# A change to a kernel

A Trainium2 kernel in Tile for eight cores. Each change is traced through the code before it is run; then its result is given, and at the end why.

## The inputs

The reference program's inputs, by name, type and shape, before any split over the cores:

~~~text
x: bfloat16 [128, 128, 256]
adj: bfloat16 [128, 128, 128]
L0_gnn_w_se: bfloat16 [3, 256]
L0_gnn_b_se: bfloat16 [3]
L0_gnn_conv1_w: bfloat16 [256, 256, 1]
L0_gnn_bn1_g: bfloat16 [256]
L0_gnn_bn1_b: bfloat16 [256]
L0_gnn_bn1_m: bfloat16 [256]
L0_gnn_bn1_v: bfloat16 [256]
L0_gnn_conv2_w: bfloat16 [256, 256, 17]
L0_gnn_bn2_g: bfloat16 [256]
L0_gnn_bn2_b: bfloat16 [256]
L0_gnn_bn2_m: bfloat16 [256]
L0_gnn_bn2_v: bfloat16 [256]
L0_gnn_w_msg: bfloat16 [256, 256]
L0_gnn_b_msg: bfloat16 [256]
L0_gnn_w_ih: bfloat16 [768, 512]
L0_gnn_b_ih: bfloat16 [768]
L0_gnn_w_hh: bfloat16 [768, 256]
L0_gnn_b_hh: bfloat16 [768]
L1_gnn_W1: bfloat16 [5, 256, 512]
L1_gnn_b1: bfloat16 [5, 512]
L1_gnn_W2: bfloat16 [5, 512, 256]
L1_gnn_b2: bfloat16 [5, 256]
L1_gnn_fusion_w: bfloat16 [5]
~~~

## The kernel

This version passes the check below. Lines that stand in the diff are not repeated here, as marked.

~~~python
import numpy as np
import ml_dtypes
import concourse.bass as bass
import concourse.tile as tile
from concourse import mybir
from concourse.replica_groups import get_cc_xor_peer_info
BF = mybir.dt.bfloat16
F32 = mybir.dt.float32
ALU = mybir.AluOpType
ACT = mybir.ActivationFunctionType
AX = mybir.AxisListType
RG = [list(range(8))]
EPS = 1e-5
GROUPS = [list(range(25)), list(range(9)), [0, 9, 10, 11, 12, 13, 14],
          [6, 7, 8, 12, 13, 14], [3, 4, 5, 9, 10, 11]]
GN = [25, 9, 7, 6, 6]
GOFF = [0, 100, 136, 164, 188, 212]
NC_ = 212
def input_shard_spec():
    ax = ("core_a", "core_b", "hbm")
    return {"x": (ax, None, None), "adj": (ax, None, None)}
def _tables():
    t = {}
    t["ident"] = np.eye(128)
    sel = np.zeros((128, NC_))
    for g, idx in enumerate(GROUPS):
        for j in range(4):
            for i, n in enumerate(idx):
                sel[32 * j + n, GOFF[g] + j * GN[g] + i] = 1
    t["sel"] = sel
    pm = np.zeros((128, 5, 32))
    for g, idx in enumerate(GROUPS):
        for j in range(4):
            for n in idx:
                pm[32 * j + n, g, idx] = 1
    t["pmask"] = pm.reshape(128, 160)
    t["eye32"] = np.tile(np.eye(32), (4, 1))
    bm = np.zeros((128, 4))
    for j in range(4):
        bm[32 * j:32 * j + 32, j] = 1
    t["bmask"] = bm
    g1 = np.zeros((128, 112))
    gid = np.array([g for g in range(1, 5) for _ in range(4 * GN[g])])
    g1[:112] = (gid[:, None] == gid[None, :])
    for g in range(1, 5):
        g1[111 + g] = gid == g
    t["g1"] = g1
    ind = np.zeros((128, 5))
    ind[np.arange(112), gid] = 1
    t["ind"] = ind
    sc0 = np.zeros((128, 128))
    sc0[:100] = sel[:, :100].T
    sc1 = np.zeros((128, 128))
    sc1[:112] = sel[:, 100:].T
    t["scat0"] = sc0
    t["scat1"] = sc1
    t["ones"] = np.ones((128, 128))
    off, o = {}, 0
    for k, v in t.items():
        off[k] = (o, v.shape[1])
        o += v.shape[1]
    return np.concatenate(list(t.values()), 1).astype(ml_dtypes.bfloat16), off
def kernel(tc, ins, outs):
    nc = tc.nc
    x, adj, out = ins["x"], ins["adj"], outs[0]
    MM, TR = nc.tensor.matmul, nc.tensor.transpose
    tab_np, toff = _tables()
    tab_d = nc.inline_tensor(tab_np, name="consttab")
    import contextlib
    st = contextlib.ExitStack()
# ... lines 71 to 78 stand in the diff
            o, w = toff[k]
            return tab[:, o:o + w]
        ident = T("ident")
# ... lines 82 to 89 stand in the diff
            for j in range(4):
# ... lines 91 to 117 stand in the diff
        bse = P.tile([128, 3], BF, name="bse")
        nc.sync.dma_start(out=bse[:], in_=ins["L0_gnn_b_se"].rearrange("(o d) -> o d", o=1).broadcast_to([128, 3]))
        adj_n = N.tile([128, 8, 2, 128], BF, name="adj_n")
        nc.sync.dma_start(out=adj_n[:], in_=adj.rearrange("b n m -> (b n m)").rearrange("(q p r m) -> p q r m", p=128, r=2, m=128))
        whh_n = N.tile([128, 6, 256], BF, name="whh_n")
        nc.sync.dma_start(out=whh_n[:], in_=ins["L0_gnn_w_hh"].rearrange("(a p) i -> p a i", p=128))
        wih_n = N.tile([128, 6, 512], BF, name="wih_n")
        nc.sync.dma_start(out=wih_n[:], in_=ins["L0_gnn_w_ih"].rearrange("(a p) i -> p a i", p=128))
        adjP = P.tile([128, 4, 32], BF, name="adjP")
        ar = adj.rearrange("(j g) n m -> j n g m", g=4)
        for j in range(4):
            nc.sync.dma_start(out=adjP[32 * j:32 * j + 32], in_=ar[j, 0:32, :, 0:32])
        w1 = P.tile([128, 5, 2, 512], BF, name="w1")
        nc.sync.dma_start(out=w1[:], in_=ins["L1_gnn_W1"].rearrange("g (k p) e -> p g k e", p=128))
        w2 = P.tile([128, 5, 4, 256], BF, name="w2")
        nc.sync.dma_start(out=w2[:], in_=ins["L1_gnn_W2"].rearrange("g (k p) e -> p g k e", p=128))
        fw = P.tile([128, 5], BF, name="fw")
        nc.sync.dma_start(out=fw[:], in_=ins["L1_gnn_fusion_w"].rearrange("(o d) -> o d", o=1).broadcast_to([128, 5]))
        P1 = P.tile([128, 4, NC_], BF, name="P1")
        P2a = P.tile([128, 4, 100], BF, name="P2a")
        P2b = P.tile([128, 4, 112], BF, name="P2b")
        SA = P.tile([128, 4, 256], BF, name="SA")
        SB = P.tile([128, 4, 256], BF, name="SB")
        o_ones, o_g1 = toff["ones"][0], toff["g1"][0]
        b2d = ins["L1_gnn_b2"]
        nc.sync.dma_start(out=P2a[100:101], in_=tab_d[0:1, o_ones:o_ones + 100].unsqueeze(1).broadcast_to([1, 4, 100]))
        nc.sync.dma_start(out=P2b[112:116], in_=tab_d[112:116, o_g1:o_g1 + 112].unsqueeze(1).broadcast_to([4, 4, 112]))
        nc.sync.dma_start(out=SA[100:101], in_=b2d[0:1, :].unsqueeze(1).broadcast_to([1, 4, 256]))
        nc.sync.dma_start(out=SB[112:116], in_=b2d[1:5, :].unsqueeze(1).broadcast_to([4, 4, 256]))
# ... lines 147 to 193 stand in the diff
        brz = P.tile([128, 4], F32, name="brz")
        nc.vector.tensor_add(brz[:], vT[:, vro["L0_gnn_b_ih"]:vro["L0_gnn_b_ih"] + 4],
                             vT[:, vro["L0_gnn_b_hh"]:vro["L0_gnn_b_hh"] + 4])
# ... lines 197 to 215 stand in the diff
                evac(w[:, k0:k0 + kk, :], ps[:])
# ... lines 217 to 225 stand in the diff
                for k in range(2):
                    MM(ps[:], c1T[:, k, 128 * m:128 * m + 128], hT[:, k, 4 * q:4 * q + 4, :], start=k == 0, stop=k == 1)
# ... lines 228 to 235 stand in the diff
            MM(ps[:], ones[0:1, :], msgb[:], start=True, stop=False)
            for i in range(2):
                b = 2 * q + i
                for k in range(2):
                    MM(ps[:, i, :], hT[:, k, b, :], wmT[:, k, :], start=False, stop=(i == 1 and k == 1))
            nc.scalar.activation(out=msg[:, 2 * q:2 * q + 2, :], in_=ps[:], func=ACT.Relu)
        for b in range(16):
            for k in range(2):
# ... lines 244 to 255 stand in the diff
        nc.vector.tensor_mul(s2[:], AR[:, :, 0:3], AR[:, :, 0:3])
        sq = P.tile([128, 16], F32, name="sq")
        nc.vector.reduce_sum(out=sq[:], in_=s2[:], axis=AX.X)
        sqh = AR[:, :, 5]
        nc.vector.tensor_copy(sqh, sq[:])
        sql = P.tile([128, 16], F32, name="sql")
        nc.vector.tensor_sub(sql[:], sq[:], sqh)
        nc.vector.tensor_copy(AR[:, :, 6], sql[:])
# ... lines 264 to 270 stand in the diff
        nc.vector.tensor_copy(ALT[:], ps[:, 0])
        nc.vector.tensor_copy(ART[:], ps[:, 1])
        E = N.tile([128, 4, 4, 128], BF, name="E")
        for j in range(4):
            ps = pp.tile([128, 4, 128], F32, name="eps", tag="pp")
            sl = slice(32 * j, 32 * j + 32)
            for g in range(4):
                MM(ps[:, g, :], ALT[sl, g, :], ART[sl, g, :], start=True, stop=True, tile_position=(32 * j, 0))
# ... lines 279 to 285 stand in the diff
            for r in range(2):
                nc.vector.tensor_mul(
                    At[:, 8 * hf:8 * hf + 8, :].rearrange("p b (n r) -> p r b n", r=2)[:, r],
                    E[:, 2 * hf:2 * hf + 2].rearrange("p g j (n r) -> p r (g j) n", r=2)[:, r],
                    ps[:, :, r, :].rearrange("p q (b n) -> p q b n", b=2))
        nmpT = P.tile([128, 2, 16, 128], BF, name="nmpT")
        for k in range(2):
            for q in range(4):
                ps = pp.tile([128, 4, 128], F32, name="nps", tag="pp")
                for i in range(4):
# ... lines 296 to 310 stand in the diff
        nc.vector.tensor_tensor(out=adjE[:], in0=adjP[:], in1=T("eye32").unsqueeze(1).broadcast_to([128, 4, 32]), op=ALU.add)
        t5 = N.tile([128, 5, 4, 32], BF, name="t5")
        nc.vector.tensor_tensor(out=t5[:], in0=adjE[:].unsqueeze(1).broadcast_to([128, 5, 4, 32]),
                                in1=T("pmask").rearrange("p (a m) -> p a m", m=32).unsqueeze(2).broadcast_to([128, 5, 4, 32]),
                                op=ALU.mult)
        deg = N.tile([128, 20], F32, name="deg")
        nc.vector.reduce_sum(out=deg[:], in_=t5[:].rearrange("p a g m -> p (a g) m"), axis=AX.X)
        dz = N.tile([128, 20], F32, name="dz")
        nc.vector.tensor_scalar(out=dz[:], in0=deg[:], scalar1=0.0, scalar2=None, op0=ALU.is_equal)
        nc.vector.tensor_add(deg[:], deg[:], dz[:])
        dinv = N.tile([128, 20], F32, name="dinv")
        nc.gpsimd.tensor_tensor(out=dinv[:], in0=deg[:], in1=mhalf[:], op=ALU.pow)
        nc.vector.tensor_scalar(out=dz[:], in0=dz[:], scalar1=-1.0, scalar2=1.0, op0=ALU.mult, op1=ALU.add)
        nc.vector.tensor_mul(dinv[:], dinv[:], dz[:])
        Bn = N.tile([128, 20, 32], BF, name="Bn")
        nc.vector.tensor_tensor(out=Bn[:], in0=t5[:].rearrange("p a g m -> p (a g) m"),
                                in1=dinv[:].unsqueeze(2).broadcast_to([128, 20, 32]), op=ALU.mult)
        BD = N.tile([128, 20, 4, 32], BF, name="BD")
        for j in range(4):
            nc.vector.tensor_scalar(out=BD[:, :, j, :], in0=Bn[:], scalar1=T("bmask")[:, j:j + 1], scalar2=None, op0=ALU.mult)
        sel = T("sel")
        dv3 = dinv[:].rearrange("p (a g) -> p a g", g=4)
        for hf in range(2):
            ps = pp.tile([128, 2, 256], F32, name="p1ps", tag="pp")
            for i in range(2):
                for a in range(5):
                    MM(ps[:, i, GOFF[a]:GOFF[a + 1]], BD[:, 4 * a + 2 * hf + i, :, :], sel[:, GOFF[a]:GOFF[a + 1]],
                       start=True, stop=True)
            for a in range(5):
                w_ = GOFF[a + 1] - GOFF[a]
                nc.vector.tensor_tensor(out=P1[:, 2 * hf:2 * hf + 2, GOFF[a]:GOFF[a + 1]], in0=ps[:, :, GOFF[a]:GOFF[a + 1]],
                                        in1=dv3[:, a, 2 * hf:2 * hf + 2].unsqueeze(2).broadcast_to([128, 2, w_]), op=ALU.mult)
        ps = pp.tile([128, 4, 128], F32, name="p2ps", tag="pp")
        for g in range(4):
            MM(ps[0:100, g, 0:100], sel[:, 0:100], P1[:, g, 0:100], start=True, stop=True)
        nc.vector.tensor_copy(P2a[0:100], ps[0:100, :, 0:100])
        ps = pp.tile([128, 4, 128], F32, name="p3ps", tag="pp")
        for g in range(4):
            MM(ps[0:112, g, 0:112], sel[:, 100:212], P1[:, g, 100:212], start=True, stop=True)
        nc.vector.tensor_tensor(out=P2b[0:112], in0=ps[0:112, :, 0:112],
                                in1=T("g1")[0:112].unsqueeze(1).broadcast_to([112, 4, 112]), op=ALU.mult)
        fmx = P.tile([128, 1], F32, name="fmx")
        nc.vector.reduce_max(out=fmx[:], in_=fw[:], axis=AX.X)
        nfm = P.tile([128, 1], F32, name="nfm")
        nc.vector.tensor_scalar_mul(nfm[:], fmx[:], -1.0)
        fe = P.tile([128, 5], F32, name="fe")
        nc.scalar.activation(out=fe[:], in_=fw[:], func=ACT.Exp, bias=nfm[:, 0:1])
        fs = P.tile([128, 1], F32, name="fs")
        nc.vector.reduce_sum(out=fs[:], in_=fe[:], axis=AX.X)
        fr = P.tile([128, 1], F32, name="fr")
        nc.vector.reciprocal(fr[:], fs[:])
        nc.vector.tensor_scalar(out=fe[:], in0=fe[:], scalar1=fr[:, 0:1], scalar2=None, op0=ALU.mult)
        fi = P.tile([128, 5], F32, name="fi")
        nc.vector.tensor_mul(fi[:], fe[:], T("ind"))
# ... lines 365 to 410 stand in the diff
                   for k in range(2) for a in range(4)]
            if j1 != 2 and j0 != 2:
                q = (j1 - 1) + (j0 - 1) // 2
                ops += [(c2T[:, k, 16, 128 * m:128 * m + 128], c1p[:, k, :, q, 4:36]) for k in range(2)]
            for i, (l, r_) in enumerate(ops):
                MM(ps[:], l, r_, start=i == 0, stop=i == len(ops) - 1)
            return ps
        def wtile(nm):
            return CW.tile([128, 16, 32], F32, name=nm)
        hph = hT[:].rearrange("p k b (s f) -> p f k b s", f=4)
        xph = xcT[:].rearrange("p k b (s f) -> p f k b s", f=4)
        a22, v20, v21 = {}, {}, {}
        for m in range(2):
            ps = prod(2, 2, m)
            a22[m] = wtile(f"a22")
            nc.scalar.copy(a22[m][:], ps[:])
        for m in range(2):
            ps = prod(1, 2, m)
            v20[m] = wtile("v20")
            V.tensor_add(v20[m][:], ps[:], a22[m][:])
        for m in range(2):
            ps = prod(3, 2, m)
            v21[m] = wtile("v21")
            V.tensor_add(v21[m][:], ps[:], a22[m][:])
        for j0 in (1, 3):
            q0 = (j0 - 1) // 2
            us = {}
            for m in range(2):
                ps = prod(2, j0, m)
                for q1, v in ((0, v20), (1, v21)):
                    t = wtile(f"tt{q1}")
                    V.tensor_add(t[:], ps[:], v[m][:])
                    G.tensor_scalar(out=t[:], in0=t[:], scalar1=bsc[:, 2 + m:3 + m], scalar2=0.0, op0=ALU.mult, op1=ALU.add)
                    G.tensor_tensor(out=t[:], in0=t[:], in1=hph[:, 2 * q1 + q0, m], op=ALU.add)
                    us[q1, m] = t
            for j1 in (1, 3):
# ... lines 447 to 552 stand in the diff
                for em in range(4):
                    ps = pp.tile([128, 4, w_], F32, name="h1ps", tag="pp")
                    for k in range(2):
                        MM(ps[:], w1[:, a, k, 128 * em:128 * em + 128], hm[:, k, :, cs], start=k == 0, stop=k == 1)
                    bb = b1T[:, 4 * a + em:4 * a + em + 1]
                    if em % 2:
                        nc.scalar.activation(out=H1[:, em, :, cs], in_=ps[:], func=ACT.Relu, bias=bb)
# ... lines 560 to 566 stand in the diff
                for k in range(2):
                    ps = pp.tile([128, 4, w_], F32, name="s2ps", tag="pp")
# ... lines 569 to 577 stand in the diff
                evac(SA[0:100, g, :], ps[0:100, 0])
                evac(SB[0:112, g, :], ps[0:112, 1])
# ... lines 580 to 594 stand in the diff
~~~

## The check

Each version is built for the chip and then run in the instruction-level simulator with its race detector on. The run must end, and the outputs must be finite and agree with the reference within bounds. A version can fail by a data race, a semaphore race, a deadlock, NaN or inf, wrong values, a read of memory that it has not written, or a refusal by the build. The simulator fills memory that was never written with NaN and refuses most reads of bytes that still belong to an earlier tile. Tile gives a tile its slot at its first write; tiles of one tag take their slots in the order in which the code first writes them, while other ready work may be reordered; a deadlock over slots is found when the kernel is built. The race detector takes semaphore waits and drains, with what follows from them, as order. Queue order serves between TensorE's matmuls and transposes, except in the row-tile case below; on another engine it does not order a compute instruction's write after an earlier compute instruction's read, whatever the distance. It also counts as data races, when nothing orders them, two engines on one PSUM bank and 32-partition quadrant, reads included; two matmuls from different row tiles of one tiling mode into one bank and quadrant; and two Pool instructions in which different Q7 cores both read or both write the same 16 partitions, the cores being counted from each operand's start partition. A wait on an engine's compute instruction covers its earlier compute instructions. Most reads of SBUF or PSUM bytes last written under another tensor's name are refused, padding included.

## Change 1, to the kernel above

~~~diff
--- before.py
+++ after.py
@@ -71,8 +71,7 @@
     with st:
         P = st.enter_context(tc.sbuf_pool(name="persist", bufs=1))
         C_cm = tc.sbuf_pool(name="conv", bufs=1)
-        pp = st.enter_context(tc.psum_pool(name="pp", bufs=6))
-        tp = st.enter_context(tc.psum_pool(name="tp", bufs=2))
+        pp = tp = st.enter_context(tc.psum_pool(name="pp", bufs=8))
         tab = P.tile([128, tab_np.shape[1]], BF, name="tab")
         nc.sync.dma_start(out=tab[:, 0:128], in_=tab_d[:, 0:128])
         def T(k):
@@ -82,8 +81,8 @@
         C = C_cm.__enter__()
         nat_cm = tc.sbuf_pool(name="nat", bufs=1)
         N = nat_cm.__enter__()
-        c1_n = N.tile([128, 2, 256], BF, name="c1_n")
-        nc.scalar.dma_start(out=c1_n[:], in_=ins["L0_gnn_conv1_w"].rearrange("(a p) i k -> p a (i k)", p=128))
+        nat1_cm = tc.sbuf_pool(name="nat1", bufs=1)
+        N1 = nat1_cm.__enter__()
         xt = P.tile([128, 4, 4, 256], BF, name="xt")
         xr = x.rearrange("(j g) (c n) d -> j n (g c) d", g=4, n=32)
         for gh in range(2):
@@ -91,27 +90,31 @@
                 eng = nc.sync if j % 2 == 0 else nc.scalar
                 eng.dma_start(out=xt[32 * j:32 * j + 32, 2 * gh:2 * gh + 2].rearrange("p g c d -> p (g c) d"),
                               in_=xr[j, :, 8 * gh:8 * gh + 8])
-        vec = P.tile([64, 128], BF, name="vec")
-        nc.vector.memset(vec[:], 0.0)
-        vro = {}
+        c1_n = N1.tile([128, 2, 256], BF, name="c1_n")
+        nc.scalar.dma_start(out=c1_n[:], in_=ins["L0_gnn_conv1_w"].rearrange("(a p) i k -> p a (i k)", p=128))
+        c2_n = N1.tile([128, 2, 256, 17], BF, name="c2_n")
+        nc.scalar.dma_start(out=c2_n[:, 0], in_=ins["L0_gnn_conv2_w"][0:128])
+        nc.sync.dma_start(out=c2_n[:, 1], in_=ins["L0_gnn_conv2_w"][128:256])
+        vecA = P.tile([14, 128], BF, name="vecA")
+        vecB = P.tile([40, 128], BF, name="vecB")
+        vro, vlate = {}, []
         r = 0
-        for nm, pat in (("L0_gnn_bn1_g", 2), ("L0_gnn_bn1_b", 2), ("L0_gnn_bn1_m", 2), ("L0_gnn_bn1_v", 2),
-                        ("L0_gnn_bn2_g", 2), ("L0_gnn_bn2_b", 2), ("L0_gnn_bn2_m", 2), ("L0_gnn_bn2_v", 2),
-                        ("L0_gnn_b_ih", 6), ("L0_gnn_b_hh", 6)):
-            nc.gpsimd.dma_start(out=vec[r:r + pat, :], in_=ins[nm].rearrange("(a p) -> a p", p=128))
+        for nm, w_, pat in (("L0_gnn_bn1_g", 2, "(a p) -> a p"), ("L0_gnn_bn1_b", 2, "(a p) -> a p"),
+                            ("L0_gnn_bn1_m", 2, "(a p) -> a p"), ("L0_gnn_bn1_v", 2, "(a p) -> a p"),
+                            ("L0_gnn_w_se", 6, "s (k p) -> (s k) p"),
+                            ("L0_gnn_bn2_g", 2, "(a p) -> a p"), ("L0_gnn_bn2_b", 2, "(a p) -> a p"),
+                            ("L0_gnn_bn2_m", 2, "(a p) -> a p"), ("L0_gnn_bn2_v", 2, "(a p) -> a p"),
+                            ("L0_gnn_b_ih", 6, "(a p) -> a p"), ("L0_gnn_b_hh", 6, "(a p) -> a p"),
+                            ("L1_gnn_b1", 20, "g (m p) -> (g m) p")):
             vro[nm] = r
-            r += pat
-        nc.gpsimd.dma_start(out=vec[r:r + 6, :], in_=ins["L0_gnn_w_se"].rearrange("s (k p) -> (s k) p", p=128))
-        vro["w_se"] = r
-        r += 6
-        nc.gpsimd.dma_start(out=vec[r:r + 20, :], in_=ins["L1_gnn_b1"].rearrange("g (m p) -> (g m) p", p=128))
-        vro["b1"] = r
-        r += 20
-        wmsg_n = N.tile([128, 2, 256], BF, name="wmsg_n")
+            src = ins[nm].rearrange(pat, p=128)
+            if r < 14:
+                nc.gpsimd.dma_start(out=vecA[r:r + w_, :], in_=src)
+            else:
+                vlate.append((vecB[r - 14:r - 14 + w_, :], src))
+            r += w_
+        wmsg_n = N1.tile([128, 2, 256], BF, name="wmsg_n")
         nc.sync.dma_start(out=wmsg_n[:], in_=ins["L0_gnn_w_msg"].rearrange("(a p) i -> p a i", p=128))
-        c2_n = N.tile([128, 2, 256, 17], BF, name="c2_n")
-        for a in range(2):
-            nc.sync.dma_start(out=c2_n[:, a], in_=ins["L0_gnn_conv2_w"][128 * a:128 * a + 128])
         msgb = P.tile([1, 2, 256], BF, name="msgb")
         nc.sync.dma_start(out=msgb[:], in_=ins["L0_gnn_b_msg"].rearrange("(o i d) -> o i d", o=1, i=1).broadcast_to([1, 2, 256]))
         nc.sync.dma_start(out=tab[:, 128:], in_=tab_d[:, 128:])
@@ -147,47 +150,69 @@
         mhalf = P.tile([128, 20], F32, name="mhalf")
         nc.gpsimd.memset(mhalf[:], -0.5)
         def rsqrt_eps(dst, var, n, shape_tmp):
-            t = P.tile([128, n], F32, name=shape_tmp)
-            nc.gpsimd.tensor_scalar(out=t[:], in0=var, scalar1=EPS, scalar2=None, op0=ALU.add)
-            nc.gpsimd.tensor_tensor(out=dst, in0=t[:], in1=mhalf[:, 0:n], op=ALU.pow)
+            return nc.gpsimd.tensor_scalar(out=dst, in0=var, scalar1=EPS, scalar2=-0.5, op0=ALU.add, op1=ALU.pow)
+        c1p = C.tile([128, 2, 16, 4, 36], BF, name="c1p")
+        nc.vector.memset(c1p[:, :, :, :, 0:2], 0.0)
+        nc.vector.memset(c1p[:, :, :, :, 34:36], 0.0)
+        AL = N.tile([128, 16, 32], BF, name="AL")
+        AR = N.tile([128, 16, 32], BF, name="AR")
+        nc.vector.memset(AL[:], 0.0)
+        nc.vector.memset(AR[:], 0.0)
+        nc.vector.memset(AL[:, :, 5:7], -1.0)
+        nc.vector.memset(AR[:, :, 3:5], 1.0)
+        flip = [0]
+        def evac(dst, src):
+            flip[0] ^= 1
+            if flip[0]:
+                nc.vector.tensor_copy(dst, src)
+            else:
+                nc.scalar.copy(dst, src)
         hT = P.tile([128, 2, 16, 128], BF, name="hT")
         st6 = P.tile([128, 16, 6], F32, name="st6")
         mv = P.tile([128, 16, 2], F32, name="mv")
         rstd = P.tile([128, 16], F32, name="rstd")
-        xn = N.tile([128, 4, 4, 256], BF, name="xn")
+        nmr = P.tile([128, 16], F32, name="nmr")
+        xn = N1.tile([128, 4, 4, 256], BF, name="xn")
         hTv = hT[:].rearrange("p k (j g) (c n) -> p k g j c n", g=4, n=32)
         for g in range(4):
+            gs = slice(4 * g, 4 * g + 4)
             for c in range(4):
                 nc.vector.bn_stats(out=st6[:, 4 * g + c, :], in_=xt[:, g, c, :])
             for c in range(4):
                 nc.vector.bn_aggr(out=mv[:, 4 * g + c, :], in_=st6[:, 4 * g + c, :])
-            rsqrt_eps(rstd[:, 4 * g:4 * g + 4], mv[:, 4 * g:4 * g + 4, 1], 4, f"rt{g}")
+            last_pow = rsqrt_eps(rstd[:, gs], mv[:, gs, 1], 4, f"rt{g}")
+            nc.vector.scalar_tensor_tensor(out=nmr[:, gs], in0=mv[:, gs, 0], scalar=-1.0, in1=rstd[:, gs],
+                                           op0=ALU.mult, op1=ALU.mult)
             for c in range(4):
                 i = 4 * g + c
-                nc.vector.tensor_scalar(out=xn[:, g, c, :], in0=xt[:, g, c, :], scalar1=mv[:, i, 0:1],
-                                        scalar2=rstd[:, i:i + 1], op0=ALU.subtract, op1=ALU.mult)
-            ps = tp.tile([128, 2, 4, 128], BF, name="tps", tag="tp")
+                nc.scalar.activation(out=xn[:, g, c, :], in_=xt[:, g, c, :], func=ACT.Relu, bias=nmr[:, i:i + 1],
+                                     scale=rstd[:, i:i + 1])
+            ps = tp.tile([128, 2, 4, 128], BF, name="tps", tag="pp")
             for k in range(2):
                 for c in range(4):
                     TR(ps[:, k, c, :], xn[:, g, c, 128 * k:128 * k + 128], ident)
             for k in range(2):
-                nc.scalar.activation(out=hTv[:, k, g], in_=ps[:, k].rearrange("p c (j n) -> p j c n", n=32), func=ACT.Relu)
-        ps = tp.tile([128, 64], BF, name="vps", tag="tp")
-        TR(ps[:], vec[:], ident[0:64, 0:64])
-        vT = P.tile([128, 64], F32, name="vT")
-        nc.vector.tensor_copy(vT[:], ps[:])
+                evac(hTv[:, k, g], ps[:, k].rearrange("p c (j n) -> p j c n", n=32))
+        with tc.issue_after(last_pow.ins):
+            for dst, src in vlate:
+                nc.gpsimd.dma_start(out=dst, in_=src)
+        vT = P.tile([128, 54], F32, name="vT")
+        ps = tp.tile([128, 64], BF, name="vps", tag="pp")
+        TR(ps[:, 0:14], vecA[:], ident[0:14, 0:14])
+        nc.vector.tensor_copy(vT[:, 0:14], ps[:, 0:14])
+        ps = tp.tile([128, 64], BF, name="vps", tag="pp")
+        TR(ps[:, 0:40], vecB[:], ident[0:40, 0:40])
+        nc.vector.tensor_copy(vT[:, 14:54], ps[:, 0:40])
+        vro["w_se"], vro["b1"] = vro["L0_gnn_w_se"], vro["L1_gnn_b1"]
         wse = P.tile([128, 3, 2], BF, name="wse")
         nc.vector.tensor_copy(wse[:], vT[:, vro["w_se"]:vro["w_se"] + 6].rearrange("p (s k) -> p s k", k=2))
-        bnv = P.tile([128, 4], F32, name="bnv")
         bni = P.tile([128, 4], F32, name="bni")
-        for i, nm in enumerate(("L0_gnn_bn1_v", "L0_gnn_bn2_v")):
-            nc.vector.tensor_copy(bnv[:, 2 * i:2 * i + 2], vT[:, vro[nm]:vro[nm] + 2])
-        rsqrt_eps(bni[:], bnv[:], 4, "bnt")
         bsc = P.tile([128, 4], F32, name="bsc")
         bbi = P.tile([128, 4], F32, name="bbi")
         for i, q in enumerate(("L0_gnn_bn1_", "L0_gnn_bn2_")):
             s = slice(2 * i, 2 * i + 2)
             vv = lambda nm: vT[:, vro[q + nm]:vro[q + nm] + 2]
+            rsqrt_eps(bni[:, s], vv("v"), 2, f"bnt{i}")
             nc.vector.tensor_mul(bsc[:, s], bni[:, s], vv("g"))
             nc.vector.tensor_mul(bbi[:, s], bsc[:, s], vv("m"))
             nc.vector.tensor_sub(bbi[:, s], vv("b"), bbi[:, s])
@@ -197,19 +222,12 @@
         bin_ = vT[:, vro["L0_gnn_b_ih"] + 4:vro["L0_gnn_b_ih"] + 6]
         bhn = vT[:, vro["L0_gnn_b_hh"] + 4:vro["L0_gnn_b_hh"] + 6]
         b1T = vT[:, vro["b1"]:vro["b1"] + 20]
-        flip = [0]
-        def evac(dst, src):
-            flip[0] ^= 1
-            if flip[0]:
-                nc.vector.tensor_copy(dst, src)
-            else:
-                nc.scalar.copy(dst, src)
         def wtrans(nat, na, nk, name):
             w = P.tile([128, nk, na * 128], BF, name=name)
             per = 8 // na if na <= 4 else 1
             for k0 in range(0, nk, per):
                 kk = min(per, nk - k0)
-                ps = tp.tile([128, kk, na * 128], BF, name="wps", tag="tp")
+                ps = tp.tile([128, kk, na * 128], BF, name="wps", tag="pp")
                 for k in range(kk):
                     for a in range(na):
                         TR(ps[:, k, 128 * a:128 * a + 128], nat[:, a, 128 * (k0 + k):128 * (k0 + k) + 128], ident)
@@ -217,9 +235,6 @@
             return w
         c1T = wtrans(c1_n, 2, 2, "c1T")
         wmT = wtrans(wmsg_n, 2, 2, "wmT")
-        c1p = C.tile([128, 2, 16, 4, 36], BF, name="c1p")
-        nc.gpsimd.memset(c1p[:, :, :, :, 0:2], 0.0)
-        nc.gpsimd.memset(c1p[:, :, :, :, 34:36], 0.0)
         for m in range(2):
             for q in range(4):
                 ps = pp.tile([128, 4, 128], F32, name="c1ps", tag="pp")
@@ -228,8 +243,57 @@
                 nc.scalar.activation(out=c1p[:, m, 4 * q:4 * q + 4, :, 2:34].rearrange("p b f s -> p b s f"),
                                      in_=ps[:].rearrange("p b (s f) -> p b s f", f=4), func=ACT.Relu,
                                      bias=bbi[:, m:m + 1], scale=bsc[:, m:m + 1])
+        c2T = C.tile([128, 2, 17, 256], BF, name="c2T")
+        for k in range(2):
+            for t0 in range(0, 17, 4):
+                tn = min(4, 17 - t0)
+                ps = tp.tile([128, tn, 256], BF, name="c2ps", tag="pp")
+                for t in range(tn):
+                    for a in range(2):
+                        TR(ps[:, t, 128 * a:128 * a + 128], c2_n[:, a, 128 * k:128 * k + 128, t0 + t], ident)
+                evac(c2T[:, k, t0:t0 + tn, :], ps[:])
+        xcT = P.tile([128, 2, 16, 128], BF, name="xcT")
+        nat1_cm.__exit__(None, None, None)
+        C2_cm = tc.sbuf_pool(name="conv2", bufs=1, reuse_waits="tile")
+        C2 = C2_cm.__enter__()
+        CW_cm = tc.sbuf_pool(name="cwork", bufs=2, reuse_waits="tile")
+        CW = CW_cm.__enter__()
+        X = [c1p[:, :, :, f, :] for f in range(4)]
+        SH = [128, 2, 16, 36]
+        F = {}
+        lo, hi = slice(0, 35), slice(1, 36)
+        def sub(nm, a, b, w, eng):
+            t = C2.tile(SH, BF, name=nm)
+            eng.tensor_tensor(out=t[:, :, :, 0:w], in0=a, in1=b, op=ALU.subtract)
+            return t
+        wt = c2T[:, :, 0:16, :].rearrange("p k (a t) o -> p t k a o", t=4)
+        def wadd(nm, a, b, eng):
+            t = C2.tile([128, 2, 4, 256], BF, name=nm)
+            eng.tensor_tensor(out=t[:], in0=a, in1=b, op=ALU.add)
+            return t
+        V, G = nc.vector, nc.gpsimd
+        Wt = {(1, 1): wt[:, 0], (1, 3): wt[:, 1], (3, 1): wt[:, 2], (3, 3): wt[:, 3]}
+        w21 = wadd("w21", wt[:, 0], wt[:, 2], V)
+        w23 = wadd("w23", wt[:, 1], wt[:, 3], V)
+        Wt[2, 1], Wt[2, 3] = w21[:], w23[:]
+        Wt[2, 2] = wadd("w22", w21[:], w23[:], V)[:]
+        Wt[1, 2] = wadd("w12", wt[:, 0], wt[:, 1], G)[:]
+        Wt[3, 2] = wadd("w32", wt[:, 2], wt[:, 3], G)[:]
+        F[2, 2] = X[3]
+        F[1, 2] = sub("F12", X[1][..., lo], X[3][..., lo], 35, V)[:]
+        F[3, 2] = sub("F32", X[1][..., hi], X[3][..., lo], 35, V)[:]
+        E10 = sub("E10", X[0], X[1], 36, G)[:]
+        E11 = sub("E11", X[2], X[3], 36, V)[:]
+        F[2, 1] = E11
+        F[1, 1] = sub("F11", E10[..., lo], E11[..., lo], 35, V)[:]
+        F[3, 1] = sub("F31", E10[..., hi], E11[..., lo], 35, V)[:]
+        E30 = sub("E30", X[2], X[1], 36, G)[:]
+        E31 = sub("E31", X[0][..., hi], X[3][..., lo], 35, V)[:]
+        F[2, 3] = E31
+        F[1, 3] = sub("F13", E30[..., lo], E31[..., lo], 35, V)[:]
+        F[3, 3] = sub("F33", E30[..., hi], E31[..., lo], 35, V)[:]
         msg = C.tile([128, 16, 256], BF, name="msg")
-        sps = tp.tile([128, 16, 3], F32, name="sps", tag="tp")
+        sps = tp.tile([128, 16, 3], F32, name="sps", tag="pp")
         ones = T("ones")
         for q in range(8):
             ps = pp.tile([128, 2, 256], F32, name="mps", tag="pp")
@@ -244,12 +308,6 @@
                 MM(sps[:, b, :], hT[:, k, b, :], wse[:, :, k], start=k == 0, stop=k == 1)
         sf = P.tile([128, 16, 3], F32, name="sf")
         nc.vector.tensor_tensor(out=sf[:], in0=sps[:], in1=bse[:].unsqueeze(1).broadcast_to([128, 16, 3]), op=ALU.add)
-        AL = N.tile([128, 16, 32], BF, name="AL")
-        AR = N.tile([128, 16, 32], BF, name="AR")
-        nc.gpsimd.memset(AL[:], 0.0)
-        nc.gpsimd.memset(AR[:], 0.0)
-        nc.gpsimd.memset(AL[:, :, 5:7], -1.0)
-        nc.gpsimd.memset(AR[:, :, 3:5], 1.0)
         nc.vector.tensor_copy(AR[:, :, 0:3], sf[:])
         nc.vector.tensor_scalar_mul(AL[:, :, 0:3], AR[:, :, 0:3], 2.0)
         s2 = P.tile([128, 16, 3], F32, name="s2")
@@ -264,7 +322,7 @@
         nc.vector.tensor_scalar_mul(AL[:, :, 3:5], AR[:, :, 5:7], -1.0)
         ALT = N.tile([128, 4, 128], BF, name="ALT")
         ART = N.tile([128, 4, 128], BF, name="ART")
-        ps = tp.tile([128, 2, 4, 128], BF, name="aps", tag="tp")
+        ps = tp.tile([128, 2, 4, 128], BF, name="aps", tag="pp")
         for s, src in enumerate((AL, AR)):
             for g in range(4):
                 TR(ps[:, s, g, :], src[:, 4 * g:4 * g + 4, :], ident)
@@ -279,7 +337,7 @@
             nc.scalar.activation(out=E[:, :, j, :], in_=ps[:], func=ACT.Exp)
         At = C.tile([128, 16, 128], BF, name="At")
         for hf in range(2):
-            ps = tp.tile([128, 4, 2, 128], BF, name="adps", tag="tp")
+            ps = tp.tile([128, 4, 2, 128], BF, name="adps", tag="pp")
             for q in range(4):
                 for r in range(2):
                     TR(ps[:, q, r, :], adj_n[:, 4 * hf + q, r, :], ident)
@@ -296,15 +354,6 @@
                     b = 4 * q + i
                     MM(ps[:, i, :], msg[:, b, 128 * k:128 * k + 128], At[:, b, :], start=True, stop=True)
                 evac(nmpT[:, k, 4 * q:4 * q + 4, :], ps[:])
-        c2T = C.tile([128, 2, 17, 256], BF, name="c2T")
-        for k in range(2):
-            for t0 in range(0, 17, 4):
-                tn = min(4, 17 - t0)
-                ps = tp.tile([128, tn, 256], BF, name="c2ps", tag="tp")
-                for t in range(tn):
-                    for a in range(2):
-                        TR(ps[:, t, 128 * a:128 * a + 128], c2_n[:, a, 128 * k:128 * k + 128, t0 + t], ident)
-                evac(c2T[:, k, t0:t0 + tn, :], ps[:])
         wihT = wtrans(wih_n, 6, 4, "wihT")
         whhT = wtrans(whh_n, 6, 2, "whhT")
         adjE = N.tile([128, 4, 32], BF, name="adjE")
@@ -365,46 +414,6 @@
         nw1 = P.tile([128, 1], F32, name="nw1")
         nc.vector.reduce_sum(out=nw1[:], in_=fi[:], axis=AX.X)
         nw0 = fe[:, 0:1]
-        nat_cm.__exit__(None, None, None)
-        xcT = P.tile([128, 2, 16, 128], BF, name="xcT")
-        C2_cm = tc.sbuf_pool(name="conv2", bufs=1, reuse_waits="tile")
-        C2 = C2_cm.__enter__()
-        CW_cm = tc.sbuf_pool(name="cwork", bufs=2, reuse_waits="tile")
-        CW = CW_cm.__enter__()
-        X = [c1p[:, :, :, f, :] for f in range(4)]
-        SH = [128, 2, 16, 36]
-        F = {}
-        lo, hi = slice(0, 35), slice(1, 36)
-        def sub(nm, a, b, w, eng):
-            t = C2.tile(SH, BF, name=nm)
-            eng.tensor_tensor(out=t[:, :, :, 0:w], in0=a, in1=b, op=ALU.subtract)
-            return t
-        wt = c2T[:, :, 0:16, :].rearrange("p k (a t) o -> p t k a o", t=4)
-        def wadd(nm, a, b, eng):
-            t = C2.tile([128, 2, 4, 256], BF, name=nm)
-            eng.tensor_tensor(out=t[:], in0=a, in1=b, op=ALU.add)
-            return t
-        V, G = nc.vector, nc.gpsimd
-        Wt = {(1, 1): wt[:, 0], (1, 3): wt[:, 1], (3, 1): wt[:, 2], (3, 3): wt[:, 3]}
-        w21 = wadd("w21", wt[:, 0], wt[:, 2], V)
-        w23 = wadd("w23", wt[:, 1], wt[:, 3], V)
-        Wt[2, 1], Wt[2, 3] = w21[:], w23[:]
-        Wt[2, 2] = wadd("w22", w21[:], w23[:], V)[:]
-        Wt[1, 2] = wadd("w12", wt[:, 0], wt[:, 1], G)[:]
-        Wt[3, 2] = wadd("w32", wt[:, 2], wt[:, 3], G)[:]
-        F[2, 2] = X[3]
-        F[1, 2] = sub("F12", X[1][..., lo], X[3][..., lo], 35, V)[:]
-        F[3, 2] = sub("F32", X[1][..., hi], X[3][..., lo], 35, V)[:]
-        E10 = sub("E10", X[0], X[1], 36, G)[:]
-        E11 = sub("E11", X[2], X[3], 36, V)[:]
-        F[2, 1] = E11
-        F[1, 1] = sub("F11", E10[..., lo], E11[..., lo], 35, V)[:]
-        F[3, 1] = sub("F31", E10[..., hi], E11[..., lo], 35, V)[:]
-        E30 = sub("E30", X[2], X[1], 36, G)[:]
-        E31 = sub("E31", X[0][..., hi], X[3][..., lo], 35, V)[:]
-        F[2, 3] = E31
-        F[1, 3] = sub("F13", E30[..., lo], E31[..., lo], 35, V)[:]
-        F[3, 3] = sub("F33", E30[..., hi], E31[..., lo], 35, V)[:]
         def prod(j1, j0, m):
             ps = pp.tile([128, 16, 32], F32, name="cps", tag="pp")
             ops = [(Wt[j1, j0][:, k, a, 128 * m:128 * m + 128], F[j1, j0][:, k, :, a:a + 32])
@@ -447,106 +456,124 @@
                 q1 = (j1 - 1) // 2
                 for m in range(2):
                     ps = prod(j1, j0, m)
-                    y = wtile("yy")
+                    y = us[q1, m]
                     V.scalar_tensor_tensor(out=y[:], in0=ps[:], scalar=bsc[:, 2 + m:3 + m], in1=us[q1, m][:],
                                            op0=ALU.mult, op1=ALU.add)
                     nc.scalar.activation(out=xph[:, 2 * q1 + q0, m], in_=y[:], func=ACT.Relu, bias=bbi[:, 2 + m:3 + m])
         CW_cm.__exit__(None, None, None)
         C2_cm.__exit__(None, None, None)
+        nat_cm.__exit__(None, None, None)
         C_cm.__exit__(None, None, None)
         W = st.enter_context(tc.sbuf_pool(name="work", bufs=2, reuse_waits="tile"))
+        L = st.enter_context(tc.sbuf_pool(name="late", bufs=1, reuse_waits="tile"))
         D = st.enter_context(tc.tile_pool(name="obuf", bufs=1, space=bass.MemoryType.DRAM))
-        obs = [D.tile([128, 32, 256], BF, name=f"ob{c}") for c in range(4)]
-        cc = st.enter_context(tc.collective(replica_groups=RG, shared_outs=[o[:] for o in obs], sems=4))
-        def gather_out(fin, c):
-            ob = obs[c]
-            ns = slice(32 * c, 32 * c + 32)
-            own = out[0:16].rearrange("(j g) n d -> j n g d", g=4)
+        pieces = [(0, 0, 4), (1, 0, 4), (2, 0, 4), (3, 0, 2), (3, 2, 4)]
+        obs = [D.tile([32, g1 - g0, 32, 256], BF, name=f"ob{i}") for i, (c, g0, g1) in enumerate(pieces)]
+        cc = st.enter_context(tc.collective(replica_groups=RG, shared_outs=[o[:] for o in obs], sems=len(pieces)))
+        def gather_out(todo):
             for arm in tc.SwitchCoreId([mybir.EngineType.Pool, mybir.EngineType.SP], n=128):
                 r = arm.logical % 8
-                if r:
-                    peer = get_cc_xor_peer_info(arm.logical, r, node_id_4=arm.node_id_4)
-                    cc.remote_dma(ob[16 * r:16 * r + 16].rearrange("(j g) n d -> j n g d", g=4), fin[:],
-                                  remote_sem=cc.sems[c], pid=peer.peer_pid, routing_id=peer.peer_routing_id,
-                                  dma_engine_mask=peer.peer_dma_mask)
-                else:
-                    n = sum(get_cc_xor_peer_info(arm.logical + q, q, node_id_4=arm.node_id_4).peer_dma_mask.bit_count()
-                            for q in range(1, 8))
-                    cc.wait_entry_barrier(synchronizes=[ob[:]])
-                    cc.wait_inc(cc.sems[c], n, acquire=[ob[:]])
-                    for j in range(4):
-                        nc.sync.dma_start(out=own[j, ns], in_=fin[32 * j:32 * j + 32])
-                    nc.sync.dma_start(out=out[16:, ns].rearrange("b n d -> b (n d)"), in_=ob[16:].rearrange("b n d -> b (n d)"))
-        x1f = P.tile([128, 4, 256], F32, name="x1f")
-        def gru(c):
+                if not r:
+                    cc.wait_entry_barrier(synchronizes=[obs[i][:] for i, _ in todo])
+                for i, fin in todo:
+                    c, g0, g1 = pieces[i]
+                    ob = obs[i]
+                    ns = slice(32 * c, 32 * c + 32)
+                    if r:
+                        peer = get_cc_xor_peer_info(arm.logical, r, node_id_4=arm.node_id_4)
+                        cc.remote_dma(ob[4 * r:4 * r + 4].rearrange("j g n d -> j n g d"), fin[:],
+                                      remote_sem=cc.sems[i], pid=peer.peer_pid, routing_id=peer.peer_routing_id,
+                                      dma_engine_mask=peer.peer_dma_mask)
+                    else:
+                        own = out[0:16].rearrange("(j g) n d -> j n g d", g=4)
+                        ov = out.rearrange("(q g) n d -> q g n d", g=4)
+                        for j in range(4):
+                            nc.sync.dma_start(out=own[j, ns, g0:g1], in_=fin[32 * j:32 * j + 32])
+                        n = sum(get_cc_xor_peer_info(arm.logical + q, q, node_id_4=arm.node_id_4).peer_dma_mask.bit_count()
+                                for q in range(1, 8))
+                        cc.wait_inc(cc.sems[i], n, acquire=[ob[:]])
+                        nc.sync.dma_start(out=ov[4:, g0:g1, ns].rearrange("q g n d -> q g (n d)"),
+                                          in_=ob[4:].rearrange("q g n d -> q g (n d)"))
+        x1f = L.tile([128, 4, 256], F32, name="x1f")
+        oTs = {}
+        def gates(i, m):
+            c, g0, g1 = pieces[i]
+            ng = g1 - g0
             ns = slice(32 * c, 32 * c + 32)
-            oT = W.tile([128, 2, 4, 4, 32], BF, name="oT")
-            rhs = [xcT[:, 0, :, ns], xcT[:, 1, :, ns], nmpT[:, 0, :, ns], nmpT[:, 1, :, ns]]
-            hh = [hT[:, 0, :, ns], hT[:, 1, :, ns]]
-            for m in range(2):
-                def gate(off, ih, wh):
-                    ps = pp.tile([128, 16, 32], F32, name="gps", tag="pp")
-                    o = off + 128 * m
-                    ops = []
-                    if wh:
-                        ops += [(whhT[:, k, o:o + 128], hh[k]) for k in range(2)]
-                    if ih:
-                        ops += [(wihT[:, k, o:o + 128], rhs[k]) for k in range(4)]
-                    for i, (l, r_) in enumerate(ops):
-                        MM(ps[:], l, r_, start=i == 0, stop=i == len(ops) - 1)
-                    return ps
-                pr = gate(0, True, True)
-                pn = gate(512, False, True)
-                pi = gate(512, True, False)
-                pz = gate(256, True, True)
-                rr = W.tile([128, 16, 32], BF, name="rr")
-                nc.scalar.activation(out=rr[:], in_=pr[:], func=ACT.Sigmoid, bias=brz[:, m:m + 1])
-                zz = W.tile([128, 16, 32], BF, name="zz")
-                nc.scalar.activation(out=zz[:], in_=pz[:], func=ACT.Sigmoid, bias=brz[:, 2 + m:3 + m])
-                t1 = W.tile([128, 16, 32], F32, name="t1")
-                nc.vector.scalar_tensor_tensor(out=t1[:], in0=pn[:], scalar=bhn[:, m:m + 1], in1=rr[:],
-                                               op0=ALU.add, op1=ALU.mult)
-                t2 = W.tile([128, 16, 32], F32, name="t2")
-                nc.vector.tensor_add(t2[:], pi[:], t1[:])
-                nn = W.tile([128, 16, 32], BF, name="nn")
-                nc.scalar.activation(out=nn[:], in_=t2[:], func=ACT.Tanh, bias=bin_[:, m:m + 1])
-                dd = W.tile([128, 16, 32], BF, name="dd")
-                nc.vector.tensor_sub(dd[:], hh[m], nn[:])
-                nc.vector.tensor_mul(dd[:], dd[:], zz[:])
-                jg = lambda t: t[:].rearrange("p (j g) n -> p j g n", g=4)
-                nc.vector.tensor_add(oT[:, m].rearrange("p g j n -> p j g n"), jg(dd), jg(nn))
-            fin = x1f if c == 0 else W.tile([128, 4, 256], BF, name="fin")
-            ps = tp.tile([128, 4, 256], BF, name="ops", tag="tp")
-            for g in range(4):
+            if m == 0:
+                oTs[i] = W.tile([128, 2, ng, 4, 32], BF, name=f"oT{ng}")
+            oT = oTs[i]
+            def sl(t, k):
+                return t[:, k, :, ns].rearrange("p (j g) n -> p j g n", g=4)[:, :, g0:g1]
+            rhs = [sl(xcT, 0), sl(xcT, 1), sl(nmpT, 0), sl(nmpT, 1)]
+            hh = [sl(hT, 0), sl(hT, 1)]
+            def gate(off, ih, wh):
+                ps = pp.tile([128, 4, ng, 32], F32, name="gps", tag="pp")
+                o = off + 128 * m
+                ops = []
+                if wh:
+                    ops += [(whhT[:, k, o:o + 128], hh[k]) for k in range(2)]
+                if ih:
+                    ops += [(wihT[:, k, o:o + 128], rhs[k]) for k in (2, 3, 0, 1)]
+                for q, (l, r_) in enumerate(ops):
+                    MM(ps[:], l, r_, start=q == 0, stop=q == len(ops) - 1)
+                return ps
+            w_ = lambda nm, dt: W.tile([128, 4, ng, 32], dt, name=f"{nm}{ng}")
+            pr = gate(0, True, True)
+            pn = gate(512, False, True)
+            pi = gate(512, True, False)
+            pz = gate(256, True, True)
+            rr = w_("rr", BF)
+            nc.scalar.activation(out=rr[:], in_=pr[:], func=ACT.Sigmoid, bias=brz[:, m:m + 1])
+            zz = w_("zz", BF)
+            nc.scalar.activation(out=zz[:], in_=pz[:], func=ACT.Sigmoid, bias=brz[:, 2 + m:3 + m])
+            t1 = w_("t1", F32)
+            nc.vector.scalar_tensor_tensor(out=t1[:], in0=pn[:], scalar=bhn[:, m:m + 1], in1=rr[:],
+                                           op0=ALU.add, op1=ALU.mult)
+            t2 = t1
+            nc.vector.tensor_add(t2[:], pi[:], t1[:])
+            nn = w_("nn", BF)
+            nc.scalar.activation(out=nn[:], in_=t2[:], func=ACT.Tanh, bias=bin_[:, m:m + 1])
+            dd = w_("dd", BF)
+            nc.vector.tensor_sub(dd[:], hh[m], nn[:])
+            nc.vector.tensor_mul(dd[:], dd[:], zz[:])
+            nc.vector.tensor_add(oT[:, m].rearrange("p g j n -> p j g n"), dd[:], nn[:])
+        def finish(i):
+            c, g0, g1 = pieces[i]
+            ng = g1 - g0
+            oT = oTs[i]
+            fin = x1f if c == 0 else W.tile([128, ng, 256], BF, name=f"fin{ng}")
+            ps = tp.tile([128, ng, 256], BF, name="ops", tag="pp")
+            for g in range(ng):
                 for m in range(2):
                     TR(ps[:, g, 128 * m:128 * m + 128], oT[:, m, g], ident)
-            nc.vector.tensor_add(fin[:], ps[:], xt[:, :, c])
-            if c:
-                gather_out(fin, c)
-        gru(0)
-        def l1():
-            s6 = W.tile([128, 4, 6], F32, name="s6")
-            m2 = W.tile([128, 4, 2], F32, name="m2")
-            rs = W.tile([128, 4], F32, name="rs")
+            nc.vector.tensor_add(fin[:], ps[:], xt[:, g0:g1, c])
+            return fin
+        h2 = L.tile([128, 4, 256], BF, name="h2")
+        hm = L.tile([128, 2, 4, NC_], BF, name="hm")
+        H1 = L.tile([128, 4, 4, NC_], BF, name="H1")
+        S2T = L.tile([128, 2, 4, NC_], BF, name="S2T")
+        def l1_norm_mix():
+            s6 = L.tile([128, 4, 6], F32, name="s6")
+            m2 = L.tile([128, 4, 2], F32, name="m2")
+            rs = L.tile([128, 4], F32, name="rs")
             for g in range(4):
                 nc.vector.bn_stats(out=s6[:, g, :], in_=x1f[:, g, :])
                 nc.vector.bn_aggr(out=m2[:, g, :], in_=s6[:, g, :])
             rsqrt_eps(rs[:], m2[:, :, 1], 4, "rtl1")
-            nm = W.tile([128, 4], F32, name="nm")
+            nm = L.tile([128, 4], F32, name="nm")
             nc.vector.scalar_tensor_tensor(out=nm[:], in0=m2[:, :, 0], scalar=-1.0, in1=rs[:], op0=ALU.mult, op1=ALU.mult)
-            h2 = P.tile([128, 4, 256], BF, name="h2")
             for g in range(4):
                 nc.scalar.activation(out=h2[:, g, :], in_=x1f[:, g, :], func=ACT.Relu, bias=nm[:, g:g + 1],
                                      scale=rs[:, g:g + 1])
-            hm = P.tile([128, 2, 4, NC_], BF, name="hm")
-            for k in range(2):
-                for hf in range(2):
+            for hf in range(2):
+                for k in range(2):
                     ps = pp.tile([128, 2, NC_], F32, name="hmps", tag="pp")
                     for i in range(2):
                         g = 2 * hf + i
                         MM(ps[:, i, :], h2[:, g, 128 * k:128 * k + 128], P1[:, g, :], start=True, stop=True)
                     evac(hm[:, k, 2 * hf:2 * hf + 2, :], ps[:])
-            H1 = P.tile([128, 4, 4, NC_], BF, name="H1")
+        def l1_mlp():
             for a in range(5):
                 w_ = GOFF[a + 1] - GOFF[a]
                 cs = slice(GOFF[a], GOFF[a + 1])
@@ -560,7 +587,6 @@
                     else:
                         nc.vector.tensor_scalar(out=H1[:, em, :, cs], in0=ps[:], scalar1=bb, scalar2=0.0,
                                                 op0=ALU.add, op1=ALU.max)
-            S2T = P.tile([128, 2, 4, NC_], BF, name="S2T")
             for a in range(5):
                 w_ = GOFF[a + 1] - GOFF[a]
                 cs = slice(GOFF[a], GOFF[a + 1])
@@ -569,9 +595,10 @@
                     for em in range(4):
                         MM(ps[:], w2[:, a, em, 128 * k:128 * k + 128], H1[:, em, :, cs], start=em == 0, stop=em == 3)
                     evac(S2T[:, k, :, cs], ps[:])
-            fin = P.tile([128, 4, 256], BF, name="fin0")
+        def l1_out():
+            fin = L.tile([128, 4, 256], BF, name="fin0")
             for g in range(4):
-                ps = tp.tile([128, 2, 256], BF, name="stps", tag="tp")
+                ps = tp.tile([128, 2, 256], BF, name="stps", tag="pp")
                 for k in range(2):
                     TR(ps[0:100, 0, 128 * k:128 * k + 128], S2T[:, k, g, 0:100], ident)
                     TR(ps[0:112, 1, 128 * k:128 * k + 128], S2T[:, k, g, 100:212], ident)
@@ -580,15 +607,34 @@
                 p2 = pp.tile([128, 2, 256], F32, name="m2ps", tag="pp")
                 MM(p2[0:100, 0, :], P2a[0:101, g, :], SA[0:101, g, :], start=True, stop=True)
                 MM(p2[0:112, 1, :], P2b[0:116, g, :], SB[0:116, g, :], start=True, stop=True)
-                ra = W.tile([128, 256], BF, name="ra")
-                rb = W.tile([128, 256], BF, name="rb")
+                ra = L.tile([128, 256], BF, name=f"ra{g}")
+                rb = L.tile([128, 256], BF, name=f"rb{g}")
                 nc.scalar.activation(out=ra[0:100], in_=p2[0:100, 0, :], func=ACT.Relu, scale=nw0[0:100])
                 nc.scalar.activation(out=rb[0:112], in_=p2[0:112, 1, :], func=ACT.Relu, scale=nw1[0:112])
                 p3 = pp.tile([128, 256], F32, name="scps", tag="pp")
                 MM(p3[:], T("scat0")[0:100, :], ra[0:100], start=True, stop=False)
                 MM(p3[:], T("scat1")[0:112, :], rb[0:112], start=False, stop=True)
                 nc.vector.tensor_add(fin[:, g, :], p3[:], x1f[:, g, :])
-            gather_out(fin, 0)
-        l1()
-        for c in range(1, 4):
-            gru(c)
+            return fin
+        gates(0, 0)
+        gates(0, 1)
+        finish(0)
+        l1_norm_mix()
+        gates(1, 0)
+        gates(1, 1)
+        f1 = finish(1)
+        gates(2, 0)
+        gather_out([(1, f1)])
+        l1_mlp()
+        gates(2, 1)
+        f2 = finish(2)
+        gates(3, 0)
+        gather_out([(2, f2)])
+        f0 = l1_out()
+        gates(3, 1)
+        f3 = finish(3)
+        gates(4, 0)
+        gather_out([(0, f0), (3, f3)])
+        gates(4, 1)
+        f4 = finish(4)
+        gather_out([(4, f4)])
~~~

### Trace

1. Hunks in order.
 a. PSUM: pools `pp` (6) and `tp` (2) become one pool, one tag "pp", `bufs=8`.
 b. SBUF: new pool `nat1` over `nat` takes c1_n, c2_n, wmsg_n, xn; DMA queues change.
 c. `vec` [64,128] splits into vecA [14,128] and vecB [40,128]; the vecB loads issue later under `tc.issue_after`.
 d. `rsqrt_eps` becomes one Pool add/pow; normalisation moves to ScalarE through `nmr`; the evacuation into hT uses `evac`.
 e. c1p and AL/AR memsets move to VectorE and earlier; vT shrinks to 54 columns.
 f. c2T, xcT, the conv2/cwork pools and the F/Wt sums move ahead of `msg`, with `nat` still open.
 g. `yy` becomes in-place on `us[q1, m]`.
 h. Output is cut into five pieces; obs become [32, ng, 32, 256]; five semaphores; gather takes a list.
 i. gru splits into `gates`/`finish`; l1 splits in three; late tiles move to pool `L`.

2. PSUM budget. The largest tiles are 2 KiB: tps 2·4·128·2 = 2048, c2ps 4·256·2 = 2048, gps 4·4·32·4 = 2048, ops 4·256·2 = 2048. Eight slots fill the 8 banks. Does one shared tag deadlock? `sps` is called before the `mps` loop, but its first write is `MM(sps[:, b, :], ...)` after it, so it holds one slot from there to the `sf` add. `gates` has pr, pn, pi, pz live: four. `l1_out` has stps, p2, p3. Code order never needs more than 8, so no cycle forms.

3. Two engines on one bank: `evac(hTv[:, k, g], ps[:, k]...)` sends k=0 to VectorE and k=1 to ScalarE on one tile, where both reads were ScalarE's before. Per the Trainium skill's PSUM page such a read pair collides. Tile serialises same-bank accesses of two engines within a tensor, and that orders the pair. bf16 reads of PSUM are legal on both engines.

4. vec rows: bn1 g,b,m,v at 0,2,4,6; w_se at 8..13; r=14. Then bn2 at 14..21, b_ih 22..27, b_hh 28..33, b1 34..53. `if r < 14` tests the start row, so w_se goes to vecA. vecB rows: 8+6+6+20 = 40, all written, so dropping the memset leaves no hole. `TR(ps[:, 0:14], vecA[:], ident[0:14, 0:14])` fills 14 columns and the copy reads only those; the second does 40. Both counts are even. Each vps is its own tile. vT columns 0..53 are all written; `b1T` is 34:54.

5. `issue_after(last_pow.ins)`: last_pow is the g=3 Pool op; it needs only mv, from xt. The delayed DMAs follow it on Pool and the vecB transpose waits on them. Nothing that last_pow needs waits on vecB, so no cycle.

6. `rsqrt_eps`: one Pool tensor_scalar, fp32 SBUF in and out, immediates EPS and -0.5. Pow on Pool already appears in the `dinv` op, and two-op Pool tensor_scalar in the conv loop; the Trainium skill does not say whether pow is allowed in this form. Variance plus EPS is positive, so no NaN. All operands start at partition 0, so each Q7 core keeps its own partitions. nmr = -mean·rstd is written before `activation(... bias=nmr, scale=rstd)`. Relu before the transpose gives the same values as after it.

7. Pool nesting: nat1 exits after c1T, wmT, c2T and the xn transposes were traced, so every reader of its four tiles is known. C2 and CW then open; exits are CW, C2, nat, C: last in, first out. N tiles (ALT, t5, BD) are made while C2 is open above; the passing code likewise allocates in P and C beneath open pools. C2 tiles over xn or c2_n wait per tile; those readers do not depend on C2.

8. Space at the new peak, P + C + N + C2 + CW, in bytes per partition, padded to 32.
 P: tab 2080, xt 8192, vecA+vecB 512, msgb 1024, w1+w2 20480, P1 1696, P2a/P2b 1696, SA/SB 4096, hT 8192, c1T/wmT 2048, xcT 8192, nmpT 8192, wihT 6144, whhT 3072; bse, adjP, fw, mhalf 416; st6, mv, rstd, nmr 640; vT, wse, bni, bsc, bbi, brz 384; sf, s2, sq, sql 512; seven fusion tiles 224. Sum 77792.
 C: 9216+17408+8192+4096 = 38912.
 N: adj_n 4096, whh_n 3072, wih_n 6144, AL/AR 2048, ALT/ART 2048, E 4096, adjE 256, t5 1280, deg/dz/dinv 288, Bn 1280, BD 5120 = 29728.
 C2: 5·4096 + 10·2304 = 43520. CW: five names · 2 · 2048 = 20480.
 Total 210432. The Trainium skill's SBUF page gives about 208 KiB usable. It fits with about 2,400 to spare; removing `yy` and moving the late tiles to L buys this. The nat1 phase is lower (174080), the late phase lower still.

9. Reads of unwritten bytes: the F tiles write w=35 or 36 of 36. prod reads a:a+32 for a up to 3, that is 0..34. E31 has 35 and is read by lo = 0:35. c1p edges are memset at 0:2 and 34:36, and the activations fill 2:34, all before the F sums.

10. In-place y: `out=y` with `in1=us[q1,m]` is the same tile with identical fp32 patterns, and in0 is PSUM, so no 2-port mode. Each us[q1,m] serves exactly one (j1,m), since j1 fixes q1. tt0 and tt1 have two slots for m=0,1; j0=3 refills after the j0=1 activations. No overwrite too early.

11. gates: `sl` gives [128,4,ng,32]; for ng=2 it has three free dims, which fits the 4-D operand layout; the old oT add used three free dims as well. Piece 3 takes g 0:2 and piece 4 g 2:4, c=3. The order (2,3,0,1) pairs wihT k with rhs k. t1 accumulates in place: `tensor_add(t2, pi, t1)` with t2 = t1, exact overlap. finish adds `xt[:, g0:g1, c]`.

12. Late slots: oT4 goes 0,1,2,3 on two buffers; piece 2's first write follows finish(0), piece 3's follows finish(1). fin4 goes f1,f2,f3; f3 waits for the reads of f1 in gather_out, traced earlier. f0 is in L. No cycle.

13. Gather: core r sends to `ob[4 * r:4 * r + 4]`, row 4r+j, index g. `ov[4:, g0:g1, ns]` has q=4r+j, batch 4q+g = 16r+4j+g, matching the old layout. own covers batches 0..15 and ov[4:] covers 16..127: disjoint. Each piece has its own `cc.sems[i]`; n is computed as before, one remote DMA per sender and piece. The entry barrier names every ob of the list before any wait, and `wait_inc` with `acquire` precedes the read of ob. Own stores before the wait read only the local fin. Send order 1,2,(0,3),4 equals wait order, so no cross-core cycle.

14. L tiles: ra{g}, rb{g} are unique per g; rows 0:100 and 0:112 are written and exactly those are read. SA, SB, P2a and P2b stay in P.

15. Weighing: no fault found. Remaining risks are the Pool add/pow form and the margin of about 2,400 bytes. The forecast is a pass.

Verdict before the run: it passes the check (chance of passing: 80 in 100).

### Result

The version was refused by the build.

~~~text
AssertionError: tensor_scalar on nc.gpsimd: op0=add and op1=pow must each be one of bypass, add, subtract, mult, max, min, is_equal, is_gt, is_ge, is_le, is_lt, the Pool engine's TENSOR_SCALAR op set (neuron-cc: NCC_IXCG966 "Instruction engine check failed (Pool)"; a bit-vector op pair is a Vector-engine-only form there, NCC_IBIR766). not_equal and the bit-vector ops run on nc.vector.tensor_scalar; divide, pow, mod and abs_max on neither engine's tensor_scalar
~~~

## Trying a fix

The message refuses a `tensor_scalar` on `nc.gpsimd` whose `op0` is add and whose `op1` is pow. Pow is outside the op set it lists for that Pool instruction, and it adds that pow is not allowed on the Vector engine's `tensor_scalar` either. The change set this off in `rsqrt_eps`, which now returns one instruction with `op0=ALU.add, op1=ALU.pow`; its first caller is the normalisation loop at g=0. Step 6 left the form open and leaned on `dinv`, but that line is a `tensor_tensor`, a different instruction. A repair can raise to -0.5 by `tensor_tensor` with `mhalf`, and return that last instruction for `last_pow.ins`. Mending the helper covers all its callers. The other printed Pool `tensor_scalar`, in the conv loop, uses mult and add, both allowed.

~~~diff
--- before.py
+++ after.py
@@ -151,5 +151,6 @@
         nc.gpsimd.memset(mhalf[:], -0.5)
         def rsqrt_eps(dst, var, n, shape_tmp):
-            return nc.gpsimd.tensor_scalar(out=dst, in0=var, scalar1=EPS, scalar2=-0.5, op0=ALU.add, op1=ALU.pow)
+            nc.gpsimd.tensor_scalar(out=dst, in0=var, scalar1=EPS, scalar2=None, op0=ALU.add)
+            return nc.gpsimd.tensor_tensor(out=dst, in0=dst, in1=mhalf[:, 0:n], op=ALU.pow)
         c1p = C.tile([128, 2, 16, 4, 36], BF, name="c1p")
         nc.vector.memset(c1p[:, :, :, :, 0:2], 0.0)
~~~

Both instructions are forms that the passing version built. The sum lands in `dst` and the power is taken in place over the same fp32 elements, so no temporary tile is added and the about 2,400 bytes of step 8 stay untouched. `mhalf` has 20 columns against n of 2 or 4. Tile orders the second instruction after the first. The build stopped early, so a slot deadlock, a space overrun or a race in the reordered parts may still show. Chance of passing: 75 in 100.

The patched version passed the check.

The run confirms that the split form builds and that the patched version passes; it was not run on a chip. The patch cures the fault. It gives up only the single-instruction `rsqrt_eps`; the temporary stays removed. No run tested the other hunks alone.

## Why change 1 failed

The rule that decides the case comes from the message: each operation of a `tensor_scalar` must belong to that instruction's own set on its engine. The code before the change was protected by keeping the operations apart, with `ALU.add` alone in the `tensor_scalar` and `ALU.pow` in a Pool `tensor_tensor` that read its exponent from `mhalf`. The value, (var + EPS) to the power -0.5, is the same in both forms.

On a chip. The build refuses this version, so no program exists and nothing reaches a chip.

The trace in hindsight. Step 6 reached the deciding line and passed it. It set "Pow on Pool already appears in the `dinv` op" beside "two-op Pool tensor_scalar in the conv loop" and let the two stand for a third form, which neither of them is. The removed lines held a hint: they paid for a temporary and read `mhalf`, though `scalar2` could have held -0.5. That suggests that the fused form was unavailable, though only the message lists the permitted operations. Step 15 named the form as a risk and still forecast a pass.

Step 8's conclusion that the tiles fit agrees with the patched version, which adds no tile and passed. Step 12 is wrong about the late slots: pieces 3 and 4 have `ng` = 2, so they use `oT2` and `fin2`. `oT4` serves pieces 0 to 2 and `fin4` only f1 and f2, so f3 does not wait for the reads of f1. Its conclusion that no cycle forms still agrees with the pass.

To carry over. When a change puts an operation into a `tensor_scalar`, by fusing two instructions or otherwise, check each operation against that instruction's own set on that engine: `pow` accepted by Pool's `tensor_tensor` says nothing about Pool's `tensor_scalar`.
